# Rescheduling the first group's row sums, z transposes, router and gate steps around the first expert blocks

A Trainium2 kernel in raw Bass, reviewed for correctness before it was run.

## The reference

~~~python
import numpy as np
import jax
import jax.numpy as jnp
def _softmax(x, axis=-1):
    return jax.nn.softmax(x, axis=axis)
def _gelu(x):
    return jax.nn.gelu(x, approximate=True)
def _silu(x):
    return jax.nn.silu(x)
def _sigmoid(x):
    return jax.nn.sigmoid(x)
def _layernorm(x, axis=-1, eps=1e-05):
    m = jnp.mean(x, axis=axis, keepdims=True)
    v = jnp.var(x, axis=axis, keepdims=True)
    return (x - m) / jnp.sqrt(v + eps)
def _scatter_add(tgt, idx, src, axis=0):
    return tgt.at[idx].add(src)
def _segment_sum(src, seg, n):
    return jax.ops.segment_sum(src, seg, n)
kernel_name = 'mk_flamingo_gated_d1_seqx_r8_348f5e'
def setup_inputs(seed: int=0):
    np.random.seed(seed)
    _w = jnp.asarray
    def _rec_inputs():
        import jax
        import jax.numpy as jnp
        _rk = jax.random.key(seed)
        x = 0.0003765 + 1 * jax.random.normal(jax.random.fold_in(_rk, 1), (8, 128, 256), jnp.float32)
        _lenS = 128 - jax.random.randint(jax.random.fold_in(_rk, 7), (8,), 0, max(1, 128 // 4) + 1, jnp.int32)
        _lenS2 = 128 - jax.random.randint(jax.random.fold_in(_rk, 8), (8,), 0, max(1, 128 // 4) + 1, jnp.int32)
        _ctx_2048P = jax.random.normal(jax.random.fold_in(_rk, 11), (8, 16, 256), jnp.float32)
        _ctx_2048c = jax.random.dirichlet(jax.random.fold_in(_rk, 511), 0.3 * jnp.ones((16,), jnp.float32), (8, 128))
        _ctx_2048t = jnp.einsum('bsk,bkd->bsd', _ctx_2048c, _ctx_2048P)
        _ctx_2048t = _ctx_2048t * jax.lax.rsqrt(jnp.mean(jnp.square(_ctx_2048t)) + 1e-12) * 0.953939
        ctx_2048 = -0.000292821 + 1.00034 * (_ctx_2048t + 0.3 * jax.random.normal(jax.random.fold_in(_rk, 611), (8, 128, 256), jnp.float32))
        _g = jax.random.normal(jax.random.fold_in(_rk, 9001), (2, 1), jnp.float32)
        _g = jnp.sign(_g) * jnp.maximum(jnp.abs(_g), 1.0) + (_g == 0) * 1.0
        g_xattn = _g[0]
        g_ffn = _g[1]
        return (x, ctx_2048, g_xattn, g_ffn)
    x, ctx_2048, g_xattn, g_ffn = _rec_inputs()
    def _L0_xattn_setup():
        import jax, jax.numpy as jnp
        import numpy as np
        key = jax.random.key(seed)
        k1, k2, k3, k4, k5 = jax.random.split(key, 5)
        B, D_MODEL, L = (2, 128, 256)
        HEAD_DIM = 8
        H = D_MODEL // HEAD_DIM
        return {'k': jax.random.normal(k1, (B, D_MODEL, L), dtype=jnp.float32), 'v': jax.random.normal(k2, (B, D_MODEL, L), dtype=jnp.float32), 'q': jax.random.normal(k3, (B, D_MODEL, L), dtype=jnp.float32), 'ssm_kernel': jax.random.normal(k4, (H, L), dtype=jnp.float32), 'D': jax.random.normal(k5, (H,), dtype=jnp.float32), 'head_dim': HEAD_DIM}
    _L0_xattn_all = _L0_xattn_setup()
    _L0_xattn_in = {k: v for k, v in _L0_xattn_all.items() if k in ('ssm_kernel', 'D')}
    del _L0_xattn_all
    def _L0_ffn_setup():
        import jax, jax.numpy as jnp
        import numpy as np
        B, S, H, E, D, K = (2, 256, 256, 8, 256, 2)
        key = jax.random.key(seed)
        ks = jax.random.split(key, 4)
        return {'x': jax.random.normal(ks[0], (B, S, H), jnp.float32), 'router_w': jax.random.normal(ks[1], (H, E), jnp.float32) / np.sqrt(H).astype(np.float32), 'router_b': jnp.zeros((E,), jnp.float32), 'expert_w': jax.random.normal(ks[2], (E, H, D), jnp.float32) / np.sqrt(H).astype(np.float32), 'expert_b': jnp.zeros((E, D), jnp.float32), 'out_w': jax.random.normal(ks[3], (D, D), jnp.float32) / np.sqrt(D).astype(np.float32), 'out_b': jnp.zeros((D,), jnp.float32)}
    _L0_ffn_all = _L0_ffn_setup()
    _L0_ffn_in = {k: v for k, v in _L0_ffn_all.items() if k in ('router_w', 'router_b', 'expert_w', 'expert_b', 'out_w', 'out_b')}
    del _L0_ffn_all
    return {'x': x, 'ctx_2048': ctx_2048, 'g_xattn': g_xattn, 'g_ffn': g_ffn, 'L0_xattn_ssm_kernel': _L0_xattn_in['ssm_kernel'], 'L0_xattn_D': _L0_xattn_in['D'], 'L0_ffn_router_w': _L0_ffn_in['router_w'], 'L0_ffn_router_b': _L0_ffn_in['router_b'], 'L0_ffn_expert_w': _L0_ffn_in['expert_w'], 'L0_ffn_expert_b': _L0_ffn_in['expert_b'], 'L0_ffn_out_w': _L0_ffn_in['out_w'], 'L0_ffn_out_b': _L0_ffn_in['out_b']}
def reference(x, ctx_2048, g_xattn, g_ffn, L0_xattn_ssm_kernel, L0_xattn_D, L0_ffn_router_w, L0_ffn_router_b, L0_ffn_expert_w, L0_ffn_expert_b, L0_ffn_out_w, L0_ffn_out_b):
    import jax
    import jax.numpy as jnp
    def _L0_xattn_ref(k, v, q, ssm_kernel, D, head_dim):
        import jax, jax.numpy as jnp
        import numpy as np
        B, HD, L = k.shape
        H = HD // head_dim
        fft_size = 2 * L
        k_ = k.reshape(B, H, head_dim, L)
        v_ = v.reshape(B, H, head_dim, L)
        q_ = q.reshape(B, H, head_dim, L)
        kv = jnp.einsum('bhil,bhjl->bijhl', k_, v_)
        kv_f = jnp.fft.rfft(kv, n=fft_size)
        kernel_f = jnp.fft.rfft(ssm_kernel, n=fft_size)
        y = jnp.fft.irfft(kv_f * kernel_f, n=fft_size)[..., :L]
        out = y + kv * D[None, None, None, :, None]
        out = jnp.einsum('bijhl,bhil->bjhl', out, q_)
        out = jnp.transpose(out, (0, 2, 1, 3)).reshape(B, H * head_dim, L)
        return out.astype(k.dtype)
    def _L0_ffn_ref(x, router_w, router_b, expert_w, expert_b, out_w, out_b):
        import jax, jax.numpy as jnp
        import numpy as np
        B, S, H, E, D, K = (2, 256, 256, 8, 256, 2)
        num_experts = expert_w.shape[0]
        router_logits = jnp.einsum('bsh,he->bse', x, router_w) + router_b
        router_probs = jax.nn.softmax(router_logits, axis=-1)
        top_k_probs, top_k_indices = jax.lax.top_k(router_probs, K)
        top_k_probs = top_k_probs / jnp.sum(top_k_probs, axis=-1, keepdims=True)
        onehot = jax.nn.one_hot(top_k_indices, num_experts, dtype=x.dtype)
        gates = jnp.einsum('bsk,bske->bse', top_k_probs, onehot)
        expert_out = jax.nn.gelu(jnp.einsum('bsh,ehd->ebsd', x, expert_w) + expert_b[:, None, None, :])
        combined = jnp.einsum('bse,ebsd->bsd', gates, expert_out)
        return jnp.einsum('bsd,df->bsf', combined, out_w) + out_b
    x = x + jnp.tanh(g_xattn[0]) * _L0_xattn_ref(ctx_2048, ctx_2048, _layernorm(x, axis=-1), L0_xattn_ssm_kernel, L0_xattn_D, 8)
    x = x + jnp.tanh(g_ffn[0]) * _L0_ffn_ref(_layernorm(x, axis=-1), L0_ffn_router_w, L0_ffn_router_b, L0_ffn_expert_w, L0_ffn_expert_b, L0_ffn_out_w, L0_ffn_out_b)
    return x
_drawn_inputs = setup_inputs
def setup_inputs(seed=0):
    import zlib
    import numpy as np
    out = dict(_drawn_inputs(seed))
    spreads = {'L0_ffn_router_b': (0.0, 0.8), 'L0_ffn_expert_b': (0.0, 0.8), 'L0_ffn_out_b': (0.0, 2.0)}
    factors = {'L0_ffn_router_w': 4.349, 'L0_ffn_expert_w': 3.868, 'L0_ffn_out_w': 3.245}
    for name, (base, spread) in spreads.items():
        noise = np.random.default_rng([zlib.crc32(name.encode()), seed]).standard_normal(out[name].shape)
        drawn = base * np.exp(spread * noise) if base else spread * noise
        out[name] = jnp.asarray(drawn.astype(out[name].dtype))
    for name, factor in factors.items():
        out[name] = (out[name] * factor).astype(out[name].dtype)
    return out
~~~

## The kernel before

This version passed the check below.

Parts that the change does not touch are left out, as marked.

~~~python
from contextlib import ExitStack
import concourse.bass as bass
from concourse import mybir
F32 = mybir.dt.float32
F32R = mybir.dt.float32r
U32 = mybir.dt.uint32
ALU = mybir.AluOpType
ACT = mybir.ActivationFunctionType
P = 128
HD = 8
HB = HD // 2
EPS = 1e-5
RING = 4
SLOTS = 6
RAW = 4
LOADS = 4
TOEP = ((0, 1), (1, 3), (4, 4), (8, 4), (12, 4))
BY_VECTOR = (0, 4, 7, 10, 13, 16, 19, 22, 25, 28)
FOLDED = (0, 4)
WARM_UP = (12, 1, 6, 1, 5, 5)
SUMS = (18, 20, 22, 24)
ZTS = (31, 31, 31, 31)
ROUTER_SPLIT = 21
X_SCALES, X1_SCALES = 12, 31
ROUTER_REL = 15
WREL = (13, 17, 21)
EARLY = 3
RAW_SPLITS = (0, 1, 3, 7, 8)
LATE_SUMS = (3, 4, 5, 6)
LATE_ZTS = (11, 11, 12, 12)
LATE_ROUTE = 13
PROJECTION_SPLIT = 6
MIXED = (13, 15, 19, 21, 23, 25, 29)
PROJECTED = 5
def flamingo_kernel(nc, x, ctx_in, g_xattn, g_ffn, ssm_kernel, ssm_d, router_w, router_b, expert_w, expert_b,
                    out_w, out_b, out):
    B, S, L = x.shape
    H = ssm_kernel.shape[0]
    E = expert_w.shape[0]
    C = L // P
    G = 2
    BG = B // G
    CB = C * BG
    ND = HB * HD
    NP = ND + HB
    HX = HD + HB - 1
    BL = B // LOADS
    EP = E // 2
    assert S == P and H * HD == P and L == C * P and C == 2 and E * 4 * L * 4 <= 16 * 2048
    with ExitStack() as stack:
        def sb(name, shape, dt=F32):
            return stack.enter_context(nc.sbuf_tensor(name, shape, dt))
        def sem(name):
            return stack.enter_context(nc.semaphore(name))
        x_t = sb("x_t", [P, B * L])
        ctx_t = sb("ctx_t", [P, B * L])
        q_t = sb("q_t", [P, B * L])
        ctxT_t = sb("ctxT_t", [P, G * H * HX * CB])
        qT_t = sb("qT_t", [P, G * H * HX * CB])
        kv_t = sb("kv_t", [P, SLOTS * CB * NP])
        toep_t = sb("toep_t", [P, H * L])
        zq_t = sb("zq_t", [P, G * CB * HD * P])
        w_hi_t = sb("w_hi_t", [P, C * E * L], F32R)
        w_lo_t = sb("w_lo_t", [P, C * E * L], F32R)
        zT_hi_t = sb("zT_hi_t", [P, B * C * P], F32R)
        zT_lo_t = sb("zT_lo_t", [P, B * C * P], F32R)
        wlast_t = sb("wlast_t", [P, E * L])
        mix_t = sb("mix_t", [P, BG * L])
        mixT_hi_t = sb("mixT_hi_t", [P, 2 * C * P], F32R)
        mixT_lo_t = sb("mixT_lo_t", [P, 2 * C * P], F32R)
        ow_hi_t = sb("ow_hi_t", [P, C * L], F32R)
        ow_lo_t = sb("ow_lo_t", [P, C * L], F32R)
        ow_t = sb("ow_t", [P, C * L])
        obias = sb("obias", [P, L])
        rw_t = sb("rw_t", [P, C * E])
        rwlast = sb("rwlast", [P, E])
        rw_hi = sb("rw_hi", [P, C * E], F32R)
        rw_lo = sb("rw_lo", [P, C * E], F32R)
        ident = sb("ident", [P, P])
        dcol = sb("dcol", [H, 1])
        gains = sb("gains", [P, 2])
        tgains = sb("tgains", [P, 2])
        halfg = sb("halfg", [P, 2])
        neghalf = sb("neghalf", [P, BG])
        stats = sb("stats", [P, BG * 6])
        mv = sb("mv", [P, BG * 2])
        negmean = sb("negmean", [P, 2 * B])
        sumsq = sb("sumsq", [P, 2 * B])
        vareps = sb("vareps", [P, 2 * B])
        rstd = sb("rstd", [P, 2 * B])
        shift = sb("shift", [P, 2 * B])
        qscale = sb("qscale", [P, B])
        junk = sb("junk", [P, 2 * L])
        topi = sb("topi", [P, BG * 8], U32)
        top = sb("top", [P, BG * 8])
        gap = sb("gap", [P, BG])
        tgap = sb("tgap", [P, BG])
        gate2 = sb("gate2", [P, 2 * BG])
        eids = sb("eids", [P, E])
        lesser_t = sb("lesser_t", [P, BG * E])
        gates_t = sb("gates_t", [P, B * E])
        scratch = nc.dram_tensor("kpad_dram", [H, L + P], F32, kind="Internal").ap()
# ... lines 103 to 132 left out
        ring = [stack.enter_context(nc.psum_tensor(f"ring{i}", [P, 512], F32)) for i in range(RING)]
        red = [stack.enter_context(nc.psum_tensor(f"red{i}", [P, 512], F32)) for i in range(2)]
        zbank = stack.enter_context(nc.psum_tensor("zbank", [P, 512], F32))
        obank = stack.enter_context(nc.psum_tensor("obank", [P, 512], F32))
# ... lines 137 to 207 left out
        x1_ready = sem("x1_ready")
        z_low_ready = sem("z_low_ready")
        router_split_ready = sem("router_split_ready")
        tops_ready = sem("tops_ready")
# ... lines 212 to 222 left out
        BLOCKS = [(b, k) for k in range(EP) for b in range(BG)] + [(b, k) for b in range(BG, B) for k in range(EP)]
# ... lines 224 to 311 left out
        def _(pool):
# ... lines 313 to 351 left out
            for n in range(2 * H):
# ... lines 353 to 366 left out
                for i in due(WREL, n - 4):
                    weights_low(i)
                if n == ZTS[0] - 1:
                    pool.wait_ge(queries_transposed, LOADS)
                    pool.memset(qv[:, :, L - 1:L], 1.0).then_inc(ones_ready, 1)
# ... lines 372 to 393 left out
        def _(act):
# ... lines 395 to 422 left out
                act.wait_ge(shifts_ready, 1)
                for b in range(BL * i, BL * (i + 1)):
                    act.activation(backwards(q_t, B * L, b * L), xn[:, b, :].rearrange("p (c n) -> p c n", c=C),
                                   ACT.Identity, scale=qscale[:, b:b + 1],
                                   bias=shift[:, b:b + 1]).then_inc(late_queries_ready, 1)
            def split_weights(e):
                act.wait_ge(weights_relative, e + 1)
                act.activation(w_hi[:, :, e, :], raw[:, e % RAW], ACT.Copy).then_inc(weights_high_ready, 1)
            def projection_high():
                act.wait_ge(out_weights_in, 16)
                act.activation(ow_hi_t[:, :], ow_t[:, :], ACT.Copy).then_inc(out_weights_high_ready, 1)
            def normalise(b):
                if b % BG == 0:
                    act.wait_ge(shifts_ready, 2 + b // BG)
                    act.wait_ge(ones_ready, 1)
                act.activation(qv[:, b, 0:L - 1], xv[:, b, 0:L - 1], ACT.Identity, scale=rstd[:, B + b:B + b + 1],
                               bias=shift[:, B + b:B + b + 1]).then_inc(z_ready, 1)
            def z_high(b):
                act.wait_ge(zT_ready, b + 1)
                act.activation(zT_hi[:, b].rearrange("p c n -> p (c n)"), zbanks[b % 2][:, 0:L],
                               ACT.Copy).then_inc(z_high_ready, 1)
            def route(g):
                act.wait_ge(logits_ready, g + 1)
                act.activation(lgT_sb[:, :], red[0][0:E, :], ACT.Copy).then_inc(logits_evacuated, 1)
            def half_gains():
                act.wait_ge(tanh_ready, 1)
                act.activation(halfg[:, 0:1], tgains[:, 1:2], ACT.Copy, scale=0.5).then_inc(half_gains_ready, 1)
                act.activation(halfg[:, 1:2], tgains[:, 1:2], ACT.Copy, scale=-0.5).then_inc(half_gains_ready, 1)
            def scale_bias():
                act.wait_ge(out_bias_in, 16)
                act.activation(obias[:, :], obias[:, :], ACT.Identity, scale=tgains[:, 1:2]).then_inc(bias_scaled, 1)
            def route_gates(g):
                act.wait_ge(gap_ready, g + 1)
                act.activation(tgap[:, :], gap[:, :], ACT.Tanh, scale=0.5).then_inc(gap_tanh_ready, 1)
                act.wait_ge(gap_tanh_ready, g + 1)
                act.wait_ge(half_gains_ready, 2)
                if g:
                    act.wait_ge(gates_ready, g)
                for k in range(2):
                    act.activation(gate2[:, BG * k:BG * (k + 1)], tgap[:, :], ACT.Identity, scale=halfg[:, k:k + 1],
                                   bias=halfg[:, 0:1]).then_inc(gate_pair_ready, 1)
            def activate(n):
                for e, m in ((0, 1), (1, 1)) if n == len(BLOCKS) - 1 else ((0, 2),):
                    act.wait_ge(experts_ready, n + e + 1)
                    y = ring[(n + e) % RING][:, 0:L * m]
                    act.activation(y, y, ACT.Gelu_apprx_tanh).then_inc(gelu_ready, 1)
            def mixed(b):
                act.wait_ge(mixture_transposed, b + 1)
                if b >= 2:
                    act.wait_ge(projected, b - 1)
                act.activation(mixT_hi[:, b % 2], obank[:, 0:C * P], ACT.Copy).then_inc(mixture_high_ready, 1)
            for c in range(C):
                evacuate(ctxT, red, context_transposed, 0, c, context_evacuated)
            act.wait_ge(gains_in, 32)
            act.activation(tgains[:, :], gains[:, :], ACT.Tanh).then_inc(tanh_ready, 1)
            half_gains()
            for c in range(C):
                evacuate(ctxT, red, context_transposed, 1, c, context_evacuated)
            evacuate(qT, (zbank, obank), queries_transposed, 0, 0, act_queries_evacuated)
            for b in range(BG, B):
                statistics(b)
            for i in range(2, LOADS):
                queries(i)
            split_weights(0)
            for c in range(C):
                evacuate(qT, (zbank, obank), queries_transposed, 1, c, act_queries_evacuated)
            split_weights(1)
            split_weights(2)
            statistics(B)
            statistics(B + 1)
            statistics(B + 2)
            statistics(B + 3)
            normalise(0)
            normalise(1)
            for b in range(BG):
                z_high(b)
                if b + 2 < BG:
                    normalise(b + 2)
            route(0)
            scale_bias()
            projection_high()
            for j, (b, k) in enumerate(BLOCKS):
                activate(j)
                for i in due(LATE_SUMS, j - 1):
                    statistics(B + BG + i)
                for i in due(RAW_SPLITS, j):
                    split_weights(len(WREL) + i)
                if j == 1:
                    route_gates(0)
                if j == LATE_ZTS[0] - 2:
                    normalise(BG)
                    normalise(BG + 1)
                if j == LATE_ZTS[0] - 1:
                    normalise(BG + 2)
                    normalise(BG + 3)
                for i in due(LATE_ZTS, j):
                    z_high(BG + i)
                if j == LATE_ROUTE:
                    route(1)
                if j == LATE_ROUTE + 2:
                    route_gates(1)
                for i in due(MIXED, j):
                    mixed(i)
            act.wait_ge(mixture_transposed, B)
            act.activation(last_mixT[:, 0:P], obank[:, 0:P], ACT.Copy).then_inc(mixture_high_ready, 1)
        @block.tensor
        def _(pe):
            pe.wait_ge(identity_ready, 1)
            def warm_up(n, bank):
                for _ in range(n):
                    pe.transpose(bank[:, 0:P], ident[:, :], ident[:, :])
            def transposed(src, banks, produced, i):
                for c in range(C):
                    for b in range(BL * i, BL * (i + 1)):
                        last = pe.transpose(banks[c][:, :].rearrange("p (n b) -> p n b", b=BG)[:, :, b % BG],
                                            src[:, b, P * c:P * (c + 1)], ident[:, :])
                last.then_inc(produced, 1)
            def context(i):
                pe.wait_ge(context_in[i], 16)
                if i >= 2:
                    pe.wait_ge(context_evacuated, 4)
                transposed(cv, red, context_transposed, i)
            def queries(i):
                if i < 2:
                    pe.wait_ge(first_queries_ready, BL * (i + 1))
                else:
                    pe.wait_ge(late_queries_ready, BL * (i - 1))
                if i >= 2:
                    pe.wait_ge(act_queries_evacuated, 2)
                    pe.wait_ge(dve_queries_evacuated, 2)
                transposed(qv, (zbank, obank), queries_transposed, i)
            def ring_free(n):
                last = n - RING
                if last >= 2 * H:
                    pe.wait_ge(mixed_in, 2 * (last - 2 * H + 1))
                elif last >= 0:
                    pe.wait_ge(read_out, last + 1)
            def convolve(n):
                g, h = divmod(n, H)
                for i, (first, _) in enumerate(TOEP):
                    if n == first:
                        pe.wait_ge(toeplitz_in[i], 16)
                if by_vector(n):
                    pe.wait_ge(dve_products_ready, BY_VECTOR.index(n) + 1)
                else:
                    pe.wait_ge(pool_products_ready, n + 1 - sum(by_vector(m) for m in range(n)))
                ring_free(n)
                y = ring[n % RING][:, 0:NP * CB].rearrange("p (n a) -> p n a", a=CB)
                src = kv[:, n % SLOTS]
                first, second = slice(0, BG), slice(BG, CB)
                within, past = toep[:, h, P:2 * P], toep[:, h, 0:P]
                pe.matmul(y[:, :, first], within, src[:, :, first], start=True, stop=True)
                pe.matmul(y[:, :, second], past, src[:, :, first], start=True, stop=False)
                pe.matmul(y[:, :, second], within, src[:, :, second], start=False, stop=True).then_inc(convolved, 1)
            def sum_channels(b):
                g = b // BG
                if b % BG == 0:
                    pe.wait_ge(read_out, (g + 1) * H)
                if b >= 2:
                    pe.wait_ge(x1_ready, b - 1)
                if b == BG:
                    pe.wait_ge(logits_evacuated, 1)
                if b == BG + 1:
                    pe.wait_ge(indices_ready, 1)
                if g:
                    pe.wait_ge(dve_folded, 2)
                    pe.wait_ge(pool_folded, 2)
                slots = [i for i in range(HD) if not HB <= i < HB + FOLDED[g]]
                for c in range(C):
                    for i in slots:
                        last = pe.matmul(red[b % 2][:, P * c:P * (c + 1)], zq[:, g, i, :, BG * c + b % BG], ident[:, :],
                                         is_transpose=True, start=(i == 0), stop=(i == slots[-1]))
                last.then_inc(summed, 1)
            def z_transposed(b):
                pe.wait_ge(z_ready, b + 1)
                if b >= 2:
                    pe.wait_ge(z_low_ready, b - 1)
                if b == BG:
                    pe.wait_ge(gates_ready, 1)
                for c in range(C):
                    last = pe.transpose(zbanks[b % 2][:, P * c:P * (c + 1)], qv[:, b, P * c:P * (c + 1)], ident[:, :])
                last.then_inc(zT_ready, 1)
            def route_logits(g):
                pe.wait_ge(router_split_ready, 2)
                pe.wait_ge(z_low_ready, BG * (g + 1))
                pe.wait_ge(x1_ready, BG * (g + 1))
                own = slice(BG * g, BG * (g + 1))
                for c in range(C):
                    for n, (w, z) in enumerate(((rw_hi, zT_hi), (rw_hi, zT_lo), (rw_lo, zT_hi))):
                        last = pe.matmul(red[0][0:E, :], w[:, E * c:E * (c + 1)], z[:, own, c, :],
                                         start=(c == 0 and n == 0), stop=(c == C - 1 and n == 2))
                last.then_inc(logits_ready, 1)
            def route_rows(g):
                pe.wait_ge(logits_evacuated, g + 1)
                for b in range(BG):
                    last = pe.transpose(red[1][:, E * b:E * (b + 1)], lgT_sb[:, P * b:P * (b + 1)], ident[0:E, 0:E])
                last.then_inc(logit_rows_ready, 1)
            def experts(n, b, k):
                ring_free(2 * H + n)
                h = ring[n % RING]
                if b == 0:
                    pe.wait_ge(weights_low_ready, 2 * k + 2)
                for e, m in ((0, 1), (1, 1)) if n == len(BLOCKS) - 1 else ((0, 2),):
                    if e:
                        h = ring[(n + 1) % RING]
                        pe.wait_ge(mixed_in, 2 * (n + 2 - RING))
                    y = h[:, 0:L * m]
                    for c in range(C):
                        hi, lo = zT_hi[:, b, c, :], zT_lo[:, b, c, :]
                        whi = w_hi[:, c, 2 * k + e:2 * k + e + m, :].rearrange("p e n -> p (e n)")
                        wlo = w_lo[:, c, 2 * k + e:2 * k + e + m, :].rearrange("p e n -> p (e n)")
                        pe.matmul(y, hi, whi, start=(c == 0), stop=False)
                        pe.matmul(y, hi, wlo, start=False, stop=False)
                        last = pe.matmul(y, lo, whi, start=False, stop=(c == C - 1))
                    last.then_inc(experts_ready, 1)
            def mix_transposed(b):
                pe.wait_ge(mixed_in, added(b, EP - 1))
                if b:
                    pe.wait_ge(mixture_low_ready, b)
                else:
                    pe.wait_ge(act_queries_evacuated, LOADS - 1)
                for c in range(C):
                    last = pe.transpose(obank[:, P * c:P * (c + 1)], mix[:, b % BG, P * c:P * (c + 1)], ident[:, :])
                last.then_inc(mixture_transposed, 1)
            def last_mixture():
                pe.wait_ge(mixture_low_ready, B - 1)
                for c in range(C):
                    pe.wait_ge(mixed_in, 2 * len(BLOCKS) + c)
                    pe.transpose((obank, red[1])[c][:, 0:P], mix[:, (B - 1) % BG, P * c:P * (c + 1)],
                                 ident[:, :]).then_inc(mixture_transposed, 1)
                pe.wait_ge(y_ready, B - 1)
                pe.wait_ge(mixture_high_ready, B)
                pe.matmul(zbank[:, 0:L], last_mixT[:, 0:P], ow[:, 0, :], start=True, stop=False)
                pe.wait_ge(mixture_low_ready, B)
                pe.matmul(zbank[:, 0:L], last_mixT[:, P:2 * P], ow[:, 1, :], start=False,
                          stop=True).then_inc(projected, 1)
            def project(b):
                if b == 0:
                    pe.wait_ge(out_weights_low_ready, 1)
                    pe.wait_ge(gates_ready, 2)
                if b:
                    pe.wait_ge(y_ready, b)
                pe.wait_ge(mixture_low_ready, b + 1)
                for c in range(C):
                    hi, lo = mixT_hi[:, b % 2, P * c:P * (c + 1)], mixT_lo[:, b % 2, P * c:P * (c + 1)]
                    pe.matmul(zbank[:, 0:L], hi, ow_hi[:, c, :], start=(c == 0), stop=False)
                    pe.matmul(zbank[:, 0:L], hi, ow_lo[:, c, :], start=False, stop=False)
                    last = pe.matmul(zbank[:, 0:L], lo, ow_hi[:, c, :], start=False, stop=(c == C - 1))
                last.then_inc(projected, 1)
            warm_up(WARM_UP[0], ring[RING - 1])
            for i in range(LOADS):
                context(i)
                warm_up(WARM_UP[i + 1], ring[RING - 1])
            for n in range(2 * H):
                convolve(n)
                if n == 0:
                    queries(0)
                    queries(1)
                if n == 14:
                    queries(2)
                if n == 15:
                    queries(3)
                for i in due(SUMS, n):
                    sum_channels(i)
                for i in due(ZTS, n):
                    z_transposed(i)
            route_logits(0)
            for j, (b, k) in enumerate(BLOCKS):
                experts(j, b, k)
                for i in due(LATE_SUMS, j):
                    sum_channels(BG + i)
                for i in due(LATE_ZTS, j):
                    z_transposed(BG + i)
                if j == 0:
                    route_rows(0)
                if j == LATE_ROUTE:
                    route_logits(1)
                if j == LATE_ROUTE + 1:
                    route_rows(1)
                for i in due(MIXED, j - PROJECTED):
                    project(i)
                for i in due(MIXED, j):
                    mix_transposed(i)
            project(B - 2)
            warm_up(WARM_UP[-1], red[0])
            last_mixture()
        @block.vector
        def _(dve):
            def statistics(b):
                dve.bn_stats(stats[:, 6 * b:6 * (b + 1)], xn[:, b, :]).then_inc(row_stats_ready, 1)
                dve.wait_ge(row_stats_ready, b + 1)
                dve.bn_aggr(mvv[:, b, :], stats[:, 6 * b:6 * (b + 1)]).then_inc(moments_ready, 1)
            def query_scales():
                dve.wait_ge(inverse_std_ready, 1)
                dve.wait_ge(tanh_ready, 1)
                dve.tensor_scalar(qscale[:, 0:BG], rstd[:, 0:BG], tgains[:, 0:1], None,
                                  ALU.mult).then_inc(first_query_scales_ready, 1)
            def evacuate_queries():
                dve.wait_ge(queries_transposed, 2)
                src = obank[:, :].rearrange("p (h i b) -> p h i b", h=H, i=HD)
                own = qT[:, 0, :, :, BG:CB]
                dve.tensor_copy(own[:, :, 0:HD], src).then_inc(dve_queries_evacuated, 1)
                dve.tensor_copy(own[:, :, HD:HX], src[:, :, 0:HX - HD]).then_inc(dve_queries_evacuated, 1)
            def queries(i):
                dve.wait_ge(first_query_scales_ready, 1)
                for b in range(BL * i, BL * (i + 1)):
                    dve.tensor_scalar(backwards(q_t, B * L, b * L), xn[:, b, :].rearrange("p (c n) -> p c n", c=C),
                                      mvv[:, b, 0:1], qscale[:, b:b + 1], ALU.subtract,
                                      ALU.mult).then_inc(first_queries_ready, 1)
            def query_products(n):
                g, h = divmod(n, H)
                if h == 0:
                    dve.wait_ge(act_queries_evacuated, 4 * g + 2)
                    dve.wait_ge(dve_queries_evacuated, 2)
                dve.wait_ge(convolved, n + 1)
                y = ring[n % RING][:, 0:NP * CB]
                pairs = y[:, 0:ND * CB].rearrange("p (d i a) -> p d i a", d=HB, i=HD)
                far = y[:, ND * CB:NP * CB].rearrange("p (i a) -> p i a", i=HB)
                q = qT[:, g, h]
                def terms(first, outer, inner, count):
                    at = (g * HD * P + h + first) * CB
                    return bass.AP(zq_t, at, [[G * CB * HD * P, P], *outer, [inner * CB, count], [1, CB]])
                dve.tensor_tensor(terms(HB * P, [[P * CB, HB]], H, HD), pairs,
                                  windows(qT_t, g, h).rearrange("p d (i a) -> p d i a", i=HD), ALU.mult)
                dve.tensor_tensor(terms(H, [[(P + H) * CB, HB - 1]], H, HD), pairs[:, 1:HB],
                                  q[:, 0:HD].unsqueeze(1).to_broadcast([P, HB - 1, HD, CB]), ALU.mult)
                dve.tensor_tensor(terms(0, [], P + H, HB), far, q[:, HB:HD], ALU.mult)
                dve.tensor_tensor(terms((HB - 1) * P + HB * H, [], H, HB), far, q[:, 0:HB],
                                  ALU.mult).then_inc(read_out, 1)
            def residual(b):
                dve.wait_ge(summed, b + 1)
                dve.wait_ge(x_rows_in[b], 16)
                row = xv[:, b, :].rearrange("p (c n) -> p c n", c=C)
                dve.tensor_tensor(row, backwards(red[b % 2], 512, 0), row, ALU.add).then_inc(x1_ready, 1)
            def z_low(b):
                dve.wait_ge(z_high_ready, b + 1)
                dve.tensor_tensor(zT_lo[:, b].rearrange("p c n -> p (c n)"), zbanks[b % 2][:, 0:L],
                                  zT_hi[:, b].rearrange("p c n -> p (c n)").bitcast(F32),
                                  ALU.subtract).then_inc(z_low_ready, 1)
            def projection_low():
                dve.wait_ge(out_weights_high_ready, 1)
                dve.tensor_tensor(ow_lo_t[:, :], ow_t[:, :], ow_hi_t[:, :].bitcast(F32),
                                  ALU.subtract).then_inc(out_weights_low_ready, 1)
            def mix_low(b):
                dve.wait_ge(mixture_high_ready, b + 1)
                dve.tensor_tensor(mixT_lo[:, b % 2], obank[:, 0:C * P], mixT_hi[:, b % 2].bitcast(F32),
                                  ALU.subtract).then_inc(mixture_low_ready, 1)
            def router_split():
                dve.wait_ge(router_relative, 1)
                dve.tensor_copy(rw_hi[:, :], rw_t[:, :]).then_inc(router_split_ready, 1)
                dve.wait_ge(router_split_ready, 1)
                dve.tensor_tensor(rw_lo[:, :], rw_t[:, :], rw_hi[:, :].bitcast(F32),
                                  ALU.subtract).then_inc(router_split_ready, 1)
            def choose(g):
                dve.wait_ge(logit_rows_ready, g + 1)
                for b in range(BG):
                    dve.max(topv[:, b, :], lgv[:, b, :]).then_inc(tops_ready, 1)
                dve.wait_ge(tops_ready, BG * (g + 1))
                dve.tensor_copy(tops, topv).then_inc(tops_copied, 1)
                dve.wait_ge(tops_copied, g + 1)
                if g:
                    dve.wait_ge(gap_tanh_ready, g)
                dve.tensor_tensor(gap[:, :], topv[:, :, 0], tops[:, :, 1], ALU.subtract).then_inc(gap_ready, 1)
                for b in range(BG):
                    last = dve.max_index(topiv[:, b, :], tops[:, b, :], lgv[:, b, :])
                last.then_inc(indices_ready, 1)
                dve.wait_ge(indices_ready, 3 * g + 1)
                dve.tensor_copy(topfv.rearrange("p k b -> p b k"), topiv[:, :, 0:2]).then_inc(indices_ready, 1)
                dve.wait_ge(indices_ready, 3 * g + 2)
                dve.tensor_tensor(hitv, eids[:, :].unsqueeze(1).unsqueeze(1).to_broadcast([P, 2, BG, E]),
                                  topfv.unsqueeze(3).to_broadcast([P, 2, BG, E]),
                                  ALU.is_equal).then_inc(indices_ready, 1)
            def weigh(g):
                dve.wait_ge(gate_pair_ready, 2 * g + 2)
                dve.wait_ge(indices_ready, 3 * g + 3)
                for k, weighed in enumerate((hitv[:, 0], lesser)):
                    dve.tensor_tensor(weighed, hitv[:, k],
                                      gate2[:, BG * k:BG * (k + 1)].unsqueeze(2).to_broadcast([P, BG, E]),
                                      ALU.mult).then_inc(hits_ready, 1)
                dve.wait_ge(hits_ready, 2 * g + 2)
                dve.tensor_tensor(gates[:, BG * g:BG * (g + 1), :], hitv[:, 0], lesser,
                                  ALU.add).then_inc(gates_ready, 1)
            def accumulate(n, b, k):
                dve.wait_ge(gelu_ready, n + 1)
                if k == 0 and b % BG == 0:
                    dve.wait_ge(gates_ready, b // BG + 1)
                if k == 0 and b >= BG:
                    dve.wait_ge(mixture_transposed, b - BG + 1)
                acc = mix[:, b % BG, :]
                for e in range(2):
                    gate = gates[:, b, 2 * k + e:2 * k + e + 1]
                    if n == len(BLOCKS) - 1 and e == 1:
                        dve.wait_ge(gelu_ready, n + 2)
                        dve.wait_ge(mixed_in, 2 * n + 1)
                        for c in range(C):
                            half = acc[:, P * c:P * (c + 1)]
                            dve.scalar_tensor_tensor(out=half, in0=ring[(n + 1) % RING][:, P * c:P * (c + 1)],
                                                     scalar=gate, in1=half, op0=ALU.mult, op1=ALU.add).then_inc(mixed_in, 1)
                    elif k == 0 and e == 0:
                        dve.tensor_scalar(acc, ring[n % RING][:, 0:L], gate, None, ALU.mult).then_inc(mixed_in, 1)
                    else:
                        dve.wait_ge(mixed_in, 2 * n + 1 if e else added(b, k - 1))
                        dve.scalar_tensor_tensor(out=acc, in0=ring[n % RING][:, L * e:L * (e + 1)], scalar=gate,
                                                 in1=acc, op0=ALU.mult, op1=ALU.add).then_inc(mixed_in, 1)
            def finish(b):
                dve.wait_ge(projected, b + 1)
                dve.wait_ge(bias_added, b + 1)
                dve.tensor_tensor(xv[:, b, :], zbank[:, 0:L], xv[:, b, :], ALU.add).then_inc(y_ready, 1)
            dve.wait_ge(taps_in, 32)
            dve.tensor_copy(kpad[:, 0:L - 1], bass.AP(mix_t, L - 1, [[BG * L, H], [-1, L - 1]]))
            dve.tensor_tensor(kpad[:, L - 1:L], taps[:, 0:1], dcol[:, :], ALU.add).then_inc(taps_reversed, 1)
            for b in range(BG):
                if b % BL == 0:
                    dve.wait_ge(x_in[b // BL], 16)
                statistics(b)
            dve.wait_ge(moments_ready, BG)
            dve.tensor_scalar(vareps[:, 0:BG], mvv[:, :, 1], EPS, None, ALU.add).then_inc(first_variances_ready, 1)
            products(dve, 0, dve_products_ready)
            query_scales()
            queries(0)
            queries(1)
            evacuate_queries()
            for n in range(2 * H):
                if by_vector(n + 3):
                    products(dve, n + 3, dve_products_ready)
                query_products(n)
                if n == ROUTER_SPLIT:
                    router_split()
                for i in due(SUMS, n - 1):
                    residual(i)
                for i in due(ZTS, n):
                    z_low(i)
            fold(dve, 1, 0, dve_folded)
            choose(0)
            weigh(0)
            fold(dve, 1, 1, dve_folded)
            for j, (b, k) in enumerate(BLOCKS):
                if j == PROJECTION_SPLIT:
                    projection_low()
                for i in due(LATE_SUMS, j - 1):
                    residual(BG + i)
                for i in due(LATE_ZTS, j):
                    z_low(BG + i)
                accumulate(j, b, k)
                if j == LATE_ROUTE + 1:
                    choose(1)
                if j == LATE_ROUTE + 2:
                    weigh(1)
                for i in due(MIXED, j - PROJECTED):
                    finish(i)
                for i in due(MIXED, j):
                    mix_low(i)
            finish(B - 2)
            dve.wait_ge(mixture_transposed, B + 1)
            dve.tensor_copy(last_mixT[:, P:2 * P], red[1][:, 0:P]).then_inc(mixture_low_ready, 1)
            finish(B - 1)
_INS = ["x", "ctx_2048", "g_xattn", "g_ffn", "L0_xattn_ssm_kernel", "L0_xattn_D", "L0_ffn_router_w", "L0_ffn_router_b",
        "L0_ffn_expert_w", "L0_ffn_expert_b", "L0_ffn_out_w", "L0_ffn_out_b"]
def kernel(**inputs):
    import numpy as _np
    import concourse.bacc as _bacc
    from concourse import mybir as _mybir
    from concourse.bass_utils import run_bass_kernel_spmd as _run
    nc = _bacc.Bacc("TRN2", target_bir_lowering=False, num_devices=1)
    arrays, args = {}, []
    for name in _INS:
        a = _np.ascontiguousarray(inputs[name])
        arrays[f"in_{name}"] = a
        args.append(nc.dram_tensor(f"in_{name}", a.shape, _mybir.dt.from_np(a.dtype), kind="ExternalInput").ap())
    shape = inputs["x"].shape
    args.append(nc.dram_tensor("out_0", shape, _mybir.dt.float32, kind="ExternalOutput").ap())
    flamingo_kernel(nc, *args)
    r = _run(nc, [arrays], core_ids=[0])
    return r.results[0]["out_0"]
~~~

## The change

The change shortens the stretch between the last convolutions and the first expert matmuls. Row sums for the first four batches run after convolutions 18 to 21, and two z transposes move beside convolutions 30 and 31. The other two transposes, the router logits and the logit rows move in among expert blocks 0 and 1. ScalarE therefore starts its Gelu work sooner, and the bias scaling and output-weight rounding wait until block 2. A per-batch wait on `z_low_ready` lets an early expert block start as soon as its own split z is complete.

~~~diff
--- before.py
+++ after.py
@@ -17,10 +17,10 @@
 TOEP = ((0, 1), (1, 3), (4, 4), (8, 4), (12, 4))
 BY_VECTOR = (0, 4, 7, 10, 13, 16, 19, 22, 25, 28)
 FOLDED = (0, 4)
 WARM_UP = (12, 1, 6, 1, 5, 5)
-SUMS = (18, 20, 22, 24)
-ZTS = (31, 31, 31, 31)
+SUMS = (18, 19, 20, 21)
+ZTS = (30, 31)
 ROUTER_SPLIT = 21
 X_SCALES, X1_SCALES = 12, 31
 ROUTER_REL = 15
 WREL = (13, 17, 21)
@@ -497,19 +497,21 @@
             for b in range(BG):
                 z_high(b)
                 if b + 2 < BG:
                     normalise(b + 2)
-            route(0)
-            scale_bias()
-            projection_high()
             for j, (b, k) in enumerate(BLOCKS):
                 activate(j)
                 for i in due(LATE_SUMS, j - 1):
                     statistics(B + BG + i)
                 for i in due(RAW_SPLITS, j):
                     split_weights(len(WREL) + i)
+                if j == 0:
+                    route(0)
                 if j == 1:
                     route_gates(0)
+                if j == 2:
+                    scale_bias()
+                    projection_high()
                 if j == LATE_ZTS[0] - 2:
                     normalise(BG)
                     normalise(BG + 1)
                 if j == LATE_ZTS[0] - 1:
@@ -621,8 +623,10 @@
                 ring_free(2 * H + n)
                 h = ring[n % RING]
                 if b == 0:
                     pe.wait_ge(weights_low_ready, 2 * k + 2)
+                if n < BG:
+                    pe.wait_ge(z_low_ready, b + 1)
                 for e, m in ((0, 1), (1, 1)) if n == len(BLOCKS) - 1 else ((0, 2),):
                     if e:
                         h = ring[(n + 1) % RING]
                         pe.wait_ge(mixed_in, 2 * (n + 2 - RING))
@@ -685,16 +689,19 @@
                 for i in due(SUMS, n):
                     sum_channels(i)
                 for i in due(ZTS, n):
                     z_transposed(i)
-            route_logits(0)
             for j, (b, k) in enumerate(BLOCKS):
                 experts(j, b, k)
                 for i in due(LATE_SUMS, j):
                     sum_channels(BG + i)
                 for i in due(LATE_ZTS, j):
                     z_transposed(BG + i)
                 if j == 0:
+                    for i in range(2, BG):
+                        z_transposed(i)
+                    route_logits(0)
+                if j == 1:
                     route_rows(0)
                 if j == LATE_ROUTE:
                     route_logits(1)
                 if j == LATE_ROUTE + 1:
@@ -851,8 +858,10 @@
                 for i in due(SUMS, n - 1):
                     residual(i)
                 for i in due(ZTS, n):
                     z_low(i)
+            z_low(2)
+            z_low(3)
             fold(dve, 1, 0, dve_folded)
             choose(0)
             weigh(0)
             fold(dve, 1, 1, dve_folded)
~~~

## The check

The check is the build for the chip, then a run in the instruction-level simulator with its race detector on. The run must end, and the outputs must be finite and agree with the reference within bounds. The ways it can end:

A. it passes
B. a data race: two accesses to the same memory (SBUF, PSUM or DRAM) that nothing orders, a PSUM bank conflict among them
C. a semaphore race: a wait that different increments can meet, or an increment or clear that is not ordered with a wait and can change what the wait sees
D. deadlock or hang: instructions wait on each other for ever, whether the build finds the cycle, the simulator stops, or the run times out
E. NaN or inf turns up in an output or on the way
F. wrong values: finite, but they differ from the reference by more than the check allows
G. a read of memory that was never written or still holds another tile's data, or an access out of bounds
H. the build refuses the kernel: no space, an operand or instruction that the hardware rules do not allow, or a check of the builder such as low-precision accumulation
I. the chip stops the program with an error

## The review, before the run

**Cross-engine order at the new seam (most risk).** ScalarE's order is `normalise(0)`, `normalise(1)`, `z_high(0)`, `normalise(2)`, `z_high(1)`, `normalise(3)`, `z_high(2)`, `z_high(3)`, `activate(0)`.
- TensorE runs `z_transposed(0)` after convolution 30. It needs `z_ready` 1, hence `shifts_ready` 2 and `ones_ready` 1.
- The GpSimd ones memset moves to n = 29 through `ZTS[0] - 1`. It waits on `queries_transposed` 4, which TensorE reaches at n = 15.
- `X1_SCALES` is 31. With six `kv` slots, GpSimd's product 31 should need only convolution 25, and TensorE has finished 30. No cycle appears.
- `experts(0)` needs `read_out` 29, `weights_low_ready` 2 and `z_low_ready` 1. VectorE gives the last at n = 30.
- `z_transposed(2)` and `(3)` need `z_low_ready` 1 and 2, both signalled before VectorE reaches its new `z_low(2)`.
- ScalarE's `z_high(2)` and `(3)` precede `activate(0)` and need only transposes that follow `experts(0)`, so the chain moves.
- `route_logits(0)` waits for `z_low_ready` 4. `route(0)` follows `activate(0)`. `route_rows(0)` follows `experts(1)`, which needs no Gelu result. `choose(0)` then feeds `route_gates(0)` at j = 1.
- TensorE first needs `mixed_in` at `experts(4)`. VectorE reaches `accumulate(0)` after `weigh(0)` and the second fold, neither of which needs block 4.

**Earlier sums.** `sum_channels(2)` after convolution 20 needs `x1_ready` 1. VectorE gives it at n = 19 after `query_products(19)`, which needs convolution 19 only. `sum_channels(3)` after convolution 21 needs `x1_ready` 2, given at n = 20. Residuals 2 and 3 then run at n = 21 and 22. Bank reuse of `red[b % 2]` stays guarded by `x1_ready, b - 1`.

**PSUM.** The Trainium skill's PSUM page warns that two engines on one bank and quadrant collide.
- Z bank 0 is rewritten only after `z_low(0)`, and z bank 1 only after `z_low(1)`.
- `red[0]` takes logits after `x1_ready` 4, and `sum_channels(4)` waits for `logits_evacuated` 1.
- `red[1]` takes logit rows after residual 3. `sum_channels(5)` waits for `indices_ready` 1.
- The `gates_ready` waits in `z_transposed(4)` and `project(0)` suggest `choose` keeps scratch in `zbank`. `choose(0)` waits for logit rows, which come after all four `z_low`, so the moved transposes cannot meet it.

**Operands of early experts.** `if n < BG: pe.wait_ge(z_low_ready, b + 1)` covers block 0. Blocks 1 onward follow `route_logits(0)`, which waited for 4. The low half implies the high half through `z_high_ready`. Blocks with b >= 4 follow `route_logits(1)`, which waits for 8.

**Counts.** `zT_ready`, `z_high_ready` and `z_low_ready` still gain one per batch in order. `due(ZTS, n)` yields 0 and 1, and the explicit calls yield 2 and 3. `logits_ready`, `logits_evacuated` and `logit_rows_ready` keep one increment per group.

**Least trusted place.** `scale_bias()` now runs at ScalarE j = 2, behind `split_weights(3)` and `split_weights(4)` at j = 0 and 1. Those wait on GpSimd's `weights_relative` 4 and 5. If GpSimd waits for `bias_scaled` before producing either, the two engines lock. That part of GpSimd's program is not shown. `finish(0)` first needs `bias_added` at j = 18. A late bias add is therefore the likelier arrangement.

**Other moved work.** `projection_high()` at j = 2 precedes VectorE's `projection_low()` at j = 6, which needs nothing newer. Arithmetic, shapes, dtypes and accumulation flags are unchanged, so values should match the earlier version.

Chances: A 82%, B 4%, C 1%, D 9%, E 1%, F 1%, G 1%, H 0.5%, I 0.5%.

Forecast: A

## The result

The version passed the check.

## An earlier try

An earlier version of this change failed with a data race:

~~~text
RaceCondition: Single-core race (core 0)
READ(zT_hi_t) without proper synchronization with prior op WRITE(zT_hi_t) which is Activation instruction #49, but this READ is only synchronized with Activation instructions through #48.
Prior Instruction I-394 : ACT Activation wait:S[zT_ready]>=1 out=[dt.float32r@zT_hi_t_set:[[2048, 128], [1, 256]]] in=[dt.float32@zbank_set:[[512, 128], [1, 256]], 0, 1, 0] func=ActivationFunctionType.Copy  update:S[z_high_ready]++1
Current Instruction I-865 :  PE Matmult wait:S[weights_low_ready]>=2 out=[dt.float32@ring0_set:[[512, 128], [1, 512]]] in=[dt.float32r@w_hi_t_set:[[4096, 128], [1, 512]], dt.float32r@zT_hi_t_set:[[2048, 128], [1, 128]]] start_tensor_calc=True stop_tensor_calc=False tile_size=(128, 128) tile_position=(0, 0) 
~~~

From that version to this one:

~~~diff
--- before.py
+++ after.py
@@ -618,18 +618,20 @@
                 pe.wait_ge(logits_evacuated, g + 1)
                 for b in range(BG):
                     last = pe.transpose(red[1][:, E * b:E * (b + 1)], lgT_sb[:, P * b:P * (b + 1)], ident[0:E, 0:E])
                 last.then_inc(logit_rows_ready, 1)
             def experts(n, b, k):
                 ring_free(2 * H + n)
                 h = ring[n % RING]
                 if b == 0:
                     pe.wait_ge(weights_low_ready, 2 * k + 2)
+                if n < BG:
+                    pe.wait_ge(z_low_ready, b + 1)
                 for e, m in ((0, 1), (1, 1)) if n == len(BLOCKS) - 1 else ((0, 2),):
                     if e:
                         h = ring[(n + 1) % RING]
                         pe.wait_ge(mixed_in, 2 * (n + 2 - RING))
                     y = h[:, 0:L * m]
                     for c in range(C):
                         hi, lo = zT_hi[:, b, c, :], zT_lo[:, b, c, :]
                         whi = w_hi[:, c, 2 * k + e:2 * k + e + m, :].rearrange("p e n -> p (e n)")
                         wlo = w_lo[:, c, 2 * k + e:2 * k + e + m, :].rearrange("p e n -> p (e n)")
~~~

## Which parts matter

Each of these was run through the same check:

- the change without its part at lines 21 to 22 (from `SUMS = (18, 20, 22, 24)`) of the kernel before: failed with a data race ("PsumBankConflict: PSUM bank conflict (core 0): PE WRITE(zbank) and the earlier Activation READ(zbank) both use PSUM bank 6, partitions 0-31, and nothing orders them: the earlier instruction is Activation instruction #53 and engine PE is only synchronized with Activation instructions through #52. Two engines may not access one 2048-byte PSUM bank within the same 32-partition quadrant at the same time, reads included and whether or not their bytes overlap (here partitions 0-127 on Activation and 0-127 on PE): the bank is one single-ported RAM per partition")
- the change without its part at lines 501 to 503 (from `route(0)`) of the kernel before: failed with a data race ("RaceCondition: Single-core race (core 0) / WRITE(qT_t) without proper synchronization with prior op WRITE(qT_t) which is Activation instruction #55, but this WRITE is only synchronized with Activation instructions through #54. / Prior Instruction I-404 : ACT Activation wait:S[logits_ready]>=1 out=[dt.float32@qT_t_set:[[2816, 8], [1, 512]]] in=[dt.float32@red0_set:[[512, 8], [1, 512]], 0, 1, 0] func=ActivationFunctionType.Copy  update:S[logits_evacuated]++1")
- the change without its part at lines 625 to 625 (from `for e, m in ((0, 1), (1, 1)) if n == len(BLOCKS) - 1 else ((0, 2),):`) of the kernel before: failed with a data race ("RaceCondition: Single-core race (core 0) / READ(zT_hi_t) without proper synchronization with prior op WRITE(zT_hi_t) which is Activation instruction #49, but this READ is only synchronized with Activation instructions through #48. / Prior Instruction I-394 : ACT Activation wait:S[zT_ready]>=1 out=[dt.float32r@zT_hi_t_set:[[2048, 128], [1, 256]]] in=[dt.float32@zbank_set:[[512, 128], [1, 256]], 0, 1, 0] func=ActivationFunctionType.Copy  update:S[z_high_ready]++1")

## Why

The change moves work in program order without changing arithmetic. It holds because each reader that lost an order inherited from earlier TensorE waits either got a wait of its own or still sits behind one.

**Operands of expert block 0.** This was the real hazard. Before the change, `route_logits(0)` stood before the block loop. Its `pe.wait_ge(z_low_ready, BG * (g + 1))` ordered every expert read of `zT_hi` and `zT_lo` for the first four batches. Now `experts(0)` comes first in TensorE's order, so that wait no longer protects it.

The repair is `if n < BG: pe.wait_ge(z_low_ready, b + 1)`. VectorE raises `z_low_ready` in `z_low`, after `dve.wait_ge(z_high_ready, b + 1)`, so one wait covers both halves.

The earlier try and the run without this line decide the point. Both failed with the same race on `zT_hi_t`. The write waits on `zT_ready` >= 1, so it is `z_high(0)`. The matmul waits on `weights_low_ready` >= 2, which `experts` asks for only at b = 0, k = 0, so it is block 0.

By the code the wait is redundant for n = 1 to 3, because `route_logits(0)` now runs between blocks 0 and 1 and waits for 4. No run separates these trips.

The number matters too. On TensorE, `experts(0)` precedes `z_transposed(2)` and `z_transposed(3)`. If block 0 waited for 4, the fourth `z_low` would need a transpose standing behind that wait, and the engines would lock (not run).

**Z banks.** Each z transpose must be issued once. `ZTS = (30, 31)` issues 0 and 1, and `for i in range(2, BG):` issues 2 and 3.

With the old `SUMS` and `ZTS` lines restored, all four are issued after convolution 31, and 2 and 3 again after block 0. The waits of a second `z_transposed(2)`, `z_ready` 3 and `z_low_ready` 1, are then already met, so nothing holds it behind the ScalarE read. That run reported a PSUM bank conflict on `zbank`. Counting from `z_high(0)` as #49 (`normalise(2)`, `z_high(1)`, `normalise(3)`, `z_high(2)`), the ScalarE read #53 is `z_high(2)`.

**Router logits.** `route(0)` must also run once. With the old three calls left before the loop, it ran again at j = 0. The second call's wait, `logits_ready` >= 1, was already satisfied, and the two ScalarE writes of `qT_t` were unordered. By the same count #55 is the first `route(0)`.

In the passing version `red[0]` goes from residuals to logits behind `x1_ready` 4. It goes from logits to the next sums behind `logits_evacuated` 1.

**Progress.** On VectorE, `z_low(2)` and `z_low(3)` stand before `choose(0)`. `choose(0)` needs logit rows, which need all four `z_low`; the reverse order would deadlock (not run). On ScalarE, `z_high(2)` and `z_high(3)` stand before `activate(0)` and need only transposes that do not depend on a Gelu. `experts(4)` is the first block to need `mixed_in`, which `accumulate(0)` supplies.

**Not settled.** The run with the old constants failed on the duplicated transposes, so it says nothing about whether the denser `SUMS` were needed. The late `scale_bias()` passed, but GpSimd's side of that exchange is not in the printed lines. No timing is shown, so the speed gain is open.

## On a chip

The pass covers ordering under the race detector and values under the simulator; nothing shown is a chip run, and no timing is given. The Trainium skill's page "ScalarE: Activation LUTs" says the chip evaluates Gelu from piecewise cubic tables with a generation error budget; since no chip run is shown, agreement on the chip would still have to be measured.

## The review in hindsight

The forecast was right. The deciding step was the paragraph on early expert operands: it saw that block 0 now precedes `route_logits(0)`, that `z_low_ready` b + 1 restores the order, and that the low half implies the high half through `z_high_ready`. The earlier try and the run without that line failed at exactly that place.

Its count of transposes, with `due(ZTS, n)` yielding 0 and 1 and the explicit calls yielding 2 and 3, is what the run with the old constants violated. Its check that `route(0)` follows `activate(0)`, with one `logits_evacuated` per group, matches what the run with the doubled call broke.

It gave least trust to `scale_bias()` behind the weight splits. That caution rested on lines that are left out above. The pass shows the feared lock does not occur.

## What to carry to other kernels

When a block that waits on a semaphore is moved later on an engine, list every later instruction on that engine that relied on that wait, and see that each one that now comes earlier has its own wait or sits behind another that covers it. Ask for the smallest count the reader needs, since a larger one may depend on work queued behind it. When a call moves from a schedule table or from before a loop to an explicit place, check that it is issued exactly once: a second issue finds its waits already met, and the runs here showed it racing.
